# A change to a kernel

A Trainium2 kernel in raw Bass. Each change is traced through the code before it is run; then its result is given, and at the end why.

## The kernel

This version passes the check below. Parts that the changes do not touch are left out, as marked.

~~~python
from contextlib import ExitStack
import concourse.bass as bass
from concourse import mybir
F32 = mybir.dt.float32
F32R = mybir.dt.float32r
F16 = mybir.dt.float16
I32 = mybir.dt.int32
ALU = mybir.AluOpType
ACT = mybir.ActivationFunctionType
AX = mybir.AxisListType
P = 128
LO_SCALE = 4096.0
EPS = 1e-5
def gnn_layer(nc, x, src, dst, etype, ew, W_self, b_self, W_rel, b_rel, ln1_g, ln1_b, ln2_g, ln2_b,
              W1, b1, W2, b2, out):
    N, D = x.shape
    E = src.shape[0]
    R = W_rel.shape[0]
    F = W1.shape[1]
    KD = D // P
    KF = F // P
    NT = -(-N // P)
    NP = NT * P
    ROWS = [min(P, N - c * P) for c in range(NT)]
    SPREAD = 16
    SPANS = [[(0, m)] if m % SPREAD == 0 else [(0, m - m % SPREAD), (m - m % SPREAD, m)] for m in ROWS]
    LOADED = [16 * len(spans) for spans in SPANS]
    EK = N // 5
    ET = E // EK
    EG = 3
    EP = ET // EG
    BW = 16
    BC = BW * R
    NB = NP // BW
    HB = 4
    HC = HB * BC
    HD = HB * BW
    NQ = NB // HB
    SL = 6
    RATE = round(EK * N / E)
    LAG, LEAD = 7, 6
    WINDOW = [(max(0, RATE * j - LAG), min(BW, RATE * j + LEAD)) for j in range(SL)]
    WD = max(hi - lo for lo, hi in WINDOW)
    W0 = [min(lo, BW - WD) for lo, _ in WINDOW]
    WK = WD * R
    RING = 2 * SL
    LATE = 2 * HB
    assert EK * ET == E and EG * EP == ET and R * EK <= 512
    UC = 1024
    EARLY = 3
    FG = [(0, 3 * P), (3 * P, NP - 3 * P)]
    base = nc.sbuf_base + (-nc.sbuf_base) % 64
    def sb(name, shape, dt, kb):
        return nc.alloc_sbuf_tensor_at(name, shape, dt, offset=base + int(kb * 1024))
    wrel_hi = sb("wrel_hi", [P, R, KD, D], F32R, 0)
    wrel_lo = sb("wrel_lo", [P, R, KD, D], F32R, 32)
    wself_hi = sb("wself_hi", [P, KD, D], F32R, 64)
    wself_lo = sb("wself_lo", [P, KD, D], F32R, 72)
    x1T_hi = sb("x1T_hi", [P, KD, NP], F32R, 64)
    x1T_lo = sb("x1T_lo", [P, KD, NP], F32R, 74)
    onehot = sb("onehot", [P, RING, NP], F16, 84)
    wkey = sb("wkey", [P, RING, 2 * WK], F16, 99)
# ... lines 63 to 65 left out
    AT_hi = sb("AT_hi", [P, 2, NT, HC], F32R, 102)
    AT_lo = sb("AT_lo", [P, 2, NT, HC], F32R, 112)
# ... lines 68 to 80 left out
    wkey_3 = sb("wkey_3", [P, SL, 2 * WK], F16, 186.5)
    fields = sb("fields", [P, 4, ET + SL], F32, 191)
    iota_src = sb("iota_src", [P, NP], F16, 193.75)
    zeros = sb("zeros", [P, 64], F16, 195.125)
    ident = sb("ident", [P, P], F32, 195.25)
    ones_r = sb("ones_r", [P, P], F32R, 195.75)
    ones = ones_r[:, :].bitcast(F32)
    key_off = sb("key_off", [P, NB, 4], F32, 196.25)
    SB = 3
    slot = sb("slot", [P, SB, 4, SL], F32, 196.875)
    A_diag = sb("A_diag", [P, HD, R], F32, 197.25)
    brel_sb = sb("brel_sb", [R, D], F32, 198.25)
    tbuf = sb("tbuf", [P, D], F32, 200.25)
    D4 = sb("D4", [R, P], F32, 204.25)
    small = sb("small", [P, 160], F32, 204.75)
    away = sb("away", [P, NP], F16, 205.5)
    f_i32 = sb("f_i32", [P, NB + 8], I32, 206.75)
    raw = sb("raw", [EP, 4, EG * EK], I32, 102)
    TF = sb("TF", [EP, 4, EG * EK], F32, 108)
    w16 = sb("w16", [EP, EG * EK], F16, 114)
    iota_blk = sb("iota_blk", [P, NB], F32, 115)
    ind = sb("ind", [EP, EG, NB], F32, 115.25)
    ov = sb("ov", [EP, EG, NB], F32, 116)
# ... lines 104 to 142 left out
    gslot = small[:, 124:128]
    psA = nc.alloc_psum_tensor("psA", [P, NT, 512], F32)
    psG = nc.alloc_psum_tensor("psG", [P, 2, 512], F32)
    psX = nc.alloc_psum_tensor("psX", [P, 512], F32)
    ctx = ExitStack()
    with ctx:
        def sem(name):
            return ctx.enter_context(nc.semaphore(name))
# ... lines 151 to 153 left out
        consts_in = sem("consts_in")
# ... lines 155 to 183 left out
        hT_a = sem("hT_a")
        hT_b = sem("hT_b")
        self_ps = sem("self_ps")
        turned = sem("turned")
        xpad = sem("xpad")
        self_ev = sem("self_ev")
        gath = sem("gath")
        oh_act = sem("oh_act")
        away_in = sem("away_in")
        keq_in = sem("keq_in")
        blk_in = sem("blk_in")
        blk_used = sem("blk_used")
        gen_in = sem("gen_in")
        gen_m = sem("gen_m")
        gen_used = sem("gen_used")
        A_ps = sem("A_ps")
        A_lo_ev = sem("A_lo_ev")
        A_ev = sem("A_ev")
        AT_a = sem("AT_a")
        AT_b = sem("AT_b")
        D_m = sem("D_m")
        G_ps = sem("G_ps")
        G_a = sem("G_a")
        G_b = sem("G_b")
        D_ps = sem("D_ps")
        D_ev = sem("D_ev")
        deg_ps = sem("deg_ps")
        deg_m = sem("deg_m")
        deg_ev = sem("deg_ev")
        W_ps = sem("W_ps")
        t_out = sem("t_out")
        ln1_s = sem("ln1_s")
        ln1_v = sem("ln1_v")
        ln1_r = sem("ln1_r")
        ln1_n = sem("ln1_n")
# ... lines 219 to 222 left out
        xT_b = sem("xT_b")
# ... lines 224 to 242 left out
        U_SELF, U_REL = 2, 2 + 2 * R
# ... lines 244 to 249 left out
        NU = len(units)
        def stage_view(u):
            v = stage[:, u % 3, :]
            return v if U_REL <= u < U_W1 else v.rearrange("p (k n) -> p k n", k=2)
        def ring(b):
            i = b % 2 if b < LATE else (b - LATE) % 3
            if i == 2:
                return onehot_3[:, :, :], wkey_3[:, :, :]
            return onehot[:, i * SL:(i + 1) * SL, :], wkey[:, i * SL:(i + 1) * SL, :]
        def ring_free(eng, b):
            if b >= LATE + 3:
                eng.wait_ge(blk_used, b - 2)
            elif b == LATE + 2:
                eng.wait_ge(*split(U_REL - 1))
                eng.wait_ge(*split(U_REL - 2))
                eng.wait_ge(*split(1))
            elif b >= 2:
                eng.wait_ge(blk_used, b - 1)
        LAST_3 = max(b for b in range(LATE, NB) if (b - LATE) % 3 == 2)
        DVE_UNITS = [1] + list(range(U_REL, U_W1))
        POOL_UNITS = [u for u in range(NU) if u not in DVE_UNITS]
        def split(u):
            if u in DVE_UNITS:
                return w_lo_dve, DVE_UNITS.index(u) + 1
            return w_lo, POOL_UNITS.index(u) + 1
        def f32(ap):
            return ap.bitcast(F32)
        def G_banks(q):
            return (psG if q < NQ - 1 else psA[:, 0:2, :])[:, :, :].rearrange("p b (k n) -> p (b k) n", k=2)
        def U_bank(i):
            return psA[:, (i + 2) % NT, :]
        def self_bank(c):
            return [psX[:, :], psG[:, 1, :]][c % 2]
        def ybank(c):
            return [psG[:, 0, :], psG[:, 1, :], psX[:, :]][c % 3]
        def low_part(eng, u):
            eng.wait_ge(w_hi, u + 1)
            done = split(u)[0]
            eng.tensor_tensor(units[u][2], stage_view(u), f32(units[u][1]), ALU.subtract).then_inc(done, 1)
        def ln1_pool(c):
            g, pool, m = nc.gpsimd, nc.gpsimd, ROWS[c]
            pool.wait_ge(ln1_v, c + 1)
            g.tensor_scalar(ve1[0:m], mv1[0:m, 1:2], EPS, None, ALU.add).then_inc(ln1_s, 1)
            pool.wait_ge(ln1_s, 2 * c + 1)
            g.tensor_tensor(rs1[0:m], ve1[0:m], mhalf[0:m, 0:1], ALU.pow).then_inc(ln1_r, 1)
            pool.wait_ge(xhat_in, c + 1)
            g.tensor_tensor(tbuf[0:m, :], tbuf[0:m, :], g1_bc[0:m, :], ALU.mult).then_inc(ln1_s, 1)
            pool.wait_ge(ln1_s, 2 * c + 2)
            g.tensor_tensor(x1[0:m, c, :], tbuf[0:m, :], b1_bc[0:m, :], ALU.add).then_inc(x1_in, 1)
        def ln1_act(c):
            a, m = nc.scalar, ROWS[c]
            a.wait_ge(ln1_n, c + 1)
            a.activation(tbuf[0:m, :], tbuf[0:m, :], ACT.Identity, scale=rs1[0:m], bias=nm1[0:m]).then_inc(xhat_in, 1)
        def turn_act(c):
            a, m = nc.scalar, ROWS[c]
            a.wait_ge(xT_ps, c + 1)
            a.copy(x1T_hi[:, :, c * P:c * P + m],
                   psX[:, :].rearrange("p (k m) -> p k m", k=KD)[:, :, 0:m]).then_inc(xT_a, 1)
        @block.sync
        def _(sp):
            sp.dma_start(raw[:, 1, :], dst.rearrange("(p e) -> p e", p=EP)).then_inc(dst_in, 16)
            sp.dma_start(raw[:, 2, :], etype.rearrange("(p e) -> p e", p=EP)).then_inc(edges_in, 16)
            for c in range(NT):
                for p0, p1 in SPANS[c]:
                    sp.dma_start(h32[p0:p1, c, :], x[c * P + p0:c * P + p1, :]).then_inc(x_in[c], 16)
            for u in range(NU):
                if u == 3:
                    for buf, vec in ((bself_bc, b_self), (g1_bc, ln1_g), (b1_bc, ln1_b)):
                        row = vec.rearrange("(a d) -> a d", a=1)
                        sp.dma_start(buf[:, :], row.broadcast_to([P, D])).then_inc(consts_in, 16)
                    sp.dma_start(brel_sb[:, :], b_rel).then_inc(consts_in, 16)
                    with nc.allow_non_contiguous_dma("bias by partition"):
                        sp.dma_start(bf1, b1.rearrange("(f p) -> p f", p=P)).then_inc(consts_in, 16)
                if u >= 3:
                    sp.wait_ge(*split(u - 3))
                if u == U_REL:
                    sp.wait_ge(blk_used, LAST_3 + 1)
                sp.dma_start(stage_view(u), units[u][0]).then_inc(stage_in[u % 3], 16)
            sp.wait_ge(W_ps, NT)
            for c in range(NT):
                for p0, p1 in SPANS[c]:
                    sp.dma_start(x_again[p0:p1, c, :], x[c * P + p0:c * P + p1, :]).then_inc(late_in, 16)
            for buf, v in ((g2_bc, ln2_g), (b2_bc, ln2_b), (bf2_bc, b2)):
                sp.dma_start(buf[:, :], v.rearrange("(a d) -> a d", a=1).broadcast_to([P, D])).then_inc(late_in, 16)
            for c in range(NT):
                sp.wait_ge(y_out, c + 1)
                for p0, p1 in SPANS[c]:
                    sp.dma_start(out[c * P + p0:c * P + p1, :], ybuf[p0:p1, c % 2, :]).then_inc(out_done[c % 2], 16)
            for i in range(2):
                sp.wait_ge(out_done[i], sum(LOADED[c] for c in range(i, NT, 2)))
        @block.gpsimd
        def _(pool):
            chain = [0]
            def link(ins):
                chain[0] += 1
                ins.then_inc(pchain, 1)
                pool.wait_ge(pchain, chain[0])
            g = nc.gpsimd
            g.iota(iota_blk[:, :], [[BW, NB]], base=0, channel_multiplier=0, allow_small_or_imprecise_dtypes=True)
            g.iota(negt, [[-1, EG]], base=0, channel_multiplier=-EG, allow_small_or_imprecise_dtypes=True)
            g.memset(mhalf, -0.5)
            g.memset(ones[:, :], 1.0).then_inc(blk_iotas, 1)
            g.iota(iota_src[:, :], [[1, NP]], base=0, channel_multiplier=0, allow_small_or_imprecise_dtypes=True)
            for j in range(SL):
                g.iota(iota_win[:, j, :], [[1, WK]], base=W0[j] * R, channel_multiplier=0,
                       allow_small_or_imprecise_dtypes=True)
            link(g.memset(key_off[:, :, :], 0.0))
            g.iota(key_off[:, :, 1], [[BC, NB]], base=0, channel_multiplier=0, allow_small_or_imprecise_dtypes=True)
            link(g.memset(ident[:, :], 0.0))
            g.affine_select(out=ident[:, :], in_=ident[:, :], compare_op=ALU.not_equal, fill=1.0, base=0,
                            pattern=[[-1, P]], channel_multiplier=1)
            g.memset(zeros[:, :], 0.0).then_inc(iotas, 1)
            pool.wait_ge(xstat, 1)
            link(g.tensor_scalar(var_e, mv[:, :, 1], EPS, None, ALU.add))
            g.tensor_tensor(rstd, var_e, mhalf, ALU.pow).then_inc(xrstd, 1)
            pool.wait_ge(xnmr, 1)
            low_part(pool, 0)
            pool.wait_ge(consts_in, 16 * 5)
            for c in range(NT):
                m = ROWS[c]
                pool.wait_ge(h_act, c + 1)
                g.tensor_tensor(x1[0:m, c, :], h32[0:m, c, :], bself_bc[0:m, :], ALU.add).then_inc(h_bs, 1)
            for c in range(NT):
                m = ROWS[c]
                pool.wait_ge(h_his, c + 1)
                g.tensor_tensor(h_lo[0:m, c, :], h32[0:m, c, :], f32(h_hi[0:m, c, :]), ALU.subtract).then_inc(h_los, 1)
            for u in range(U_SELF, U_REL):
                if u == U_REL - 2:
                    pool.wait_ge(self_ps, NT)
                low_part(pool, u)
            for c in range(NT):
                ln1_pool(c)
            pool.wait_ge(W_ps, NT)
            for u in range(U_W1, NU):
                low_part(pool, u)
            pool.wait_ge(late_in, sum(LOADED) + 16 * 3)
            for c in range(NT):
                m = ROWS[c]
                pool.wait_ge(xT_ps, c + 1)
                g.tensor_tensor(x_again[0:m, c, :], x_again[0:m, c, :], b2_bc[0:m, :], ALU.add)
                g.tensor_tensor(x1[0:m, c, :], x1[0:m, c, :], bf2_bc[0:m, :], ALU.add).then_inc(x1b, 1)
            for c in range(NT):
                m, b = ROWS[c], c % 2
                pool.wait_ge(ln2_v, c + 1)
                link(g.tensor_scalar(ve2[0:m, b:b + 1], mv2[0:m, b, 1:2], EPS, None, ALU.add))
                g.tensor_tensor(rs2[0:m, b:b + 1], ve2[0:m, b:b + 1], mhalf[0:m, 0:1], ALU.pow).then_inc(ln2_r, 1)
        @block.scalar
        def _(act):
            a = nc.scalar
            act.dma_start(raw[:, 3, :], ew.bitcast(I32).rearrange("(p e) -> p e", p=EP)).then_inc(edges_in, 16)
            act.dma_start(raw[:, 0, :], src.rearrange("(p e) -> p e", p=EP)).then_inc(edges_in, 16)
            def high_part(u):
                act.wait_ge(stage_in[u % 3], 16 * (u // 3 + 1))
                if u == U_REL:
                    act.wait_ge(blk_used, NB)
                if u == U_W1:
                    act.wait_ge(G_ps, 2 * NQ)
                a.copy(units[u][1], stage_view(u)).then_inc(w_hi, 1)
            act.wait_ge(blk_iotas, 1)
            a.activation(nm1, ones[:, 0:1], ACT.Relu).then_inc(table_in, 1)
            act.wait_ge(edges_in, 16 * 3)
            a.copy(w16[:, :], raw[:, 3, :].bitcast(F32)).then_inc(w_high_in, 1)
            act.wait_ge(w_high_in, 1)
            a.copy(TF[:, 2, :], w16[:, :]).then_inc(w_high_in, 1)
            a.copy(TF[:, 0, :], raw[:, 0, :]).then_inc(srcs, 1)
            high_part(0)
            high_part(1)
            act.wait_ge(xnmr, 1)
            def h_of(c):
                m = ROWS[c]
                a.activation(h32[0:m, c, :], h32[0:m, c, :], ACT.Relu, scale=rstd[0:m, c:c + 1],
                             bias=nmr[0:m, c:c + 1]).then_inc(h_act, 1)
            def h_high(c):
                a.copy(h_hi[0:ROWS[c], c, :], h32[0:ROWS[c], c, :]).then_inc(h_his, 1)
            def hT_high(c):
                m = ROWS[c]
                act.wait_ge(hT_ps, c + 1)
                if c >= 2:
                    act.wait_ge(self_ps, c - 1)
                a.copy(hT[c % 2][:, 0, :, 0:m],
                       psG[:, 0, :].rearrange("p (k m) -> p k m", k=KD)[:, :, 0:m]).then_inc(hT_a, 1)
            def onehot_last(b):
                act.wait_ge(gath, b + 1)
                if b == 0:
                    act.wait_ge(iotas, 1)
                ring_free(act, b)
                if b >= 1:
                    act.wait_ge(oh_act, b)
                a.activation(away[0:EK, :], iota_src[0:EK, :], ACT.Abs, scale=-1.0,
                             bias=slot[0:EK, b % SB, 0, SL - 1:SL]).then_inc(away_in, 1)
                act.wait_ge(away_in, b + 1)
                a.activation(ring(b)[0][0:EK, SL - 1, :], away[0:EK, :], ACT.Relu, scale=-1.0,
                             bias=ones[0:EK, 0:1]).then_inc(oh_act, 1)
            h_of(0)
            h_of(1)
            hT_high(0)
            for c in range(2, NT):
                h_of(c)
            hT_high(1)
            onehot_last(0)
            onehot_last(1)
            high_part(U_SELF)
            act.wait_ge(h_act, NT)
            for c in range(NT):
                h_high(c)
# ... lines 455 to 459 left out
            def A_low_weights(q):
                act.wait_ge(A_ps, q + 1)
                if q >= 1:
                    act.wait_ge(AT_b, q)
                a.mul(A32[:, :, :], psA[:, :, HC:2 * HC], 1.0 / LO_SCALE).then_inc(A_lo_ev, 1)
            def A_high(q):
                act.wait_ge(A_ev, q + 1)
                if q >= 2:
                    act.wait_ge(G_ps, 2 * (q - 1))
                a.copy(AT_hi[:, q % 2, :, :], A32[:, :, :]).then_inc(AT_a, 1)
            def G_high(q, banks):
                act.wait_ge(G_ps, 2 * q + banks[-1] + 1)
                if q == 0:
                    act.wait_ge(h_bs, NT)
                    act.wait_ge(h_los, NT)
                    act.wait_ge(self_ps, NT)
                if q % 2 == 0 and q >= 2:
                    act.wait_ge(W_ps, q // 2)
                h, k0, k1 = q % 2, 2 * banks[0], 2 * banks[-1] + 2
                a.copy(G_hi[:, k0:k1, :, h * HD:(h + 1) * HD],
                       G_banks(q)[:, k0:k1, :].rearrange("p k (d r) -> p k r d", r=R)).then_inc(G_a, len(banks))
# ... lines 481 to 523 left out
            for g0, n in FG:
                for f in range(KF):
                    if i == NT:
                        turn_act(NT - 1)
                    act.wait_ge(U_ps, i + 1)
                    if i >= 2:
                        act.wait_ge(U_b, i - 1)
                    a.activation(u32[:, i % 2, 0:n], U_bank(i)[:, 0:n], ACT.Gelu,
                                 bias=bf1[:, f:f + 1]).then_inc(U_g, 1)
# ... lines 533 to 536 left out
        def _(dve):
            v = nc.vector
            chain = [0]
            def link(ins):
                chain[0] += 1
                ins.then_inc(dchain, 1)
                dve.wait_ge(dchain, chain[0])
            def firsts(q):
                return [dve.value_load(f_i32[0:1, HB * q + i:HB * q + i + 1], min_val=0, max_val=ET)
                        for i in range(HB)]
# ... lines 547 to 554 left out
            dve.wait_ge(fcnt, 1)
            v.tensor_copy(f_i32[:, 0:NB], psX[:, 0:NB]).then_inc(first_in, 1)
            v.tensor_copy(fcol[:, :], psX[:, 0:NB]).then_inc(first_in, 1)
            v.memset(fields[:, :, ET:ET + SL], -1.0)
            def row_stats(c):
                dve.wait_ge(x_in[c], LOADED[c])
                return v.bn_stats(stats[0:ROWS[c], c, :], h32[0:ROWS[c], c, :])
# ... lines 562 to 566 left out
            link(v.tensor_tensor(TF[:, 3, :], raw[:, 3, :].bitcast(F32), TF[:, 2, :], ALU.subtract))
            v.tensor_scalar(TF[:, 3, :], TF[:, 3, :], LO_SCALE, None, ALU.mult).then_inc(efields, 1)
            for c in range(1, NT):
                i = row_stats(c)
# ... lines 571 to 584 left out
            v.scalar_tensor_tensor(out=nmr, in0=mv[:, :, 0], scalar=-1.0, in1=rstd, op0=ALU.mult,
                                   op1=ALU.mult).then_inc(xnmr, 1)
            def pick(b, first):
                if b >= SB:
                    dve.wait_ge(oh_act, b - SB + 1)
                off = key_off[0:EK, b, :].unsqueeze(2).broadcast_to([EK, 4, SL])
                v.tensor_tensor(slot[0:EK, b % SB, :, :], fields[0:EK, :, bass.ds(first, SL)], off,
                                ALU.subtract).then_inc(gath, 1)
            def build(b):
                dve.wait_ge(gath, b + 1)
                f = slot[0:EK, b % SB, :, :]
                v.tensor_tensor(keq[0:EK, b % 2, :, :], iota_win[0:EK, :, :],
                                f[:, 1, :].unsqueeze(2).broadcast_to([EK, SL, WK]), ALU.is_equal).then_inc(keq_in, 1)
                ring_free(dve, b)
                if (b + 1) % HB:
                    pick(b + 1, r[(b + 1) % HB])
                oh, wk = ring(b)
                for j in range(SL - 1):
                    v.tensor_scalar(oh[0:EK, j, :], iota_src[0:EK, :], f[:, 0, j:j + 1], None, ALU.is_equal)
                dve.wait_ge(keq_in, b + 1)
                v.tensor_tensor(wk[0:EK, :, :].rearrange("e s (h n) -> e s h n", h=2),
                                keq[0:EK, b % 2, :, :].unsqueeze(2).broadcast_to([EK, SL, 2, WK]),
                                f[:, 2:4, :].rearrange("e h s -> e s h").unsqueeze(3).broadcast_to([EK, SL, 2, WK]),
                                ALU.mult).then_inc(blk_in, 1)
            def low_A(q):
                dve.wait_ge(AT_a, q + 1)
                if q >= 2:
                    dve.wait_ge(G_ps, 2 * (q - 1))
                v.tensor_tensor(AT_lo[:, q % 2, :, :], A32[:, :, :], f32(AT_hi[:, q % 2, :, :]),
                                ALU.subtract).then_inc(AT_b, 1)
            def evac_A(q):
                dve.wait_ge(A_lo_ev, q + 1)
                v.tensor_tensor(A32[:, :, :], psA[:, :, 0:HC], A32[:, :, :], ALU.add).then_inc(A_ev, 1)
            def evac_G(q, banks):
                h, k0, k1 = q % 2, 2 * banks[0], 2 * banks[-1] + 2
                dve.wait_ge(G_a, 2 * q + banks[-1] + 1)
                v.tensor_tensor(G_lo[:, k0:k1, :, h * HD:(h + 1) * HD],
                                G_banks(q)[:, k0:k1, :].rearrange("p k (d r) -> p k r d", r=R),
                                f32(G_hi[:, k0:k1, :, h * HD:(h + 1) * HD]), ALU.subtract).then_inc(G_b, len(banks))
            def evac_D(q):
                h = q % 2
                dve.wait_ge(D_ps, q + 1)
                v.tensor_tensor(A_diag[0:R, :, :], psX[0:R, 0:HC].rearrange("p (d r) -> p d r", r=R),
                                ident[0:R, 0:R].unsqueeze(1).broadcast_to([R, HD, R]), ALU.mult).then_inc(D_m, 1)
                if q % 2 == 0 and q >= 2:
                    dve.wait_ge(W_ps, q // 2)
                dve.wait_ge(D_m, q + 1)
                v.tensor_reduce(D4[:, h * HD:(h + 1) * HD], A_diag[0:R, :, :], AX.X, ALU.add).then_inc(D_ev, 1)
            def inv_deg(c):
                m = ROWS[c]
                dve.wait_ge(deg_ps, c + 1)
                v.tensor_scalar(rdeg[0:m, c:c + 1], psG[0:m, 0, 0:1], 1.0, None, ALU.max).then_inc(deg_m, 1)
                dve.wait_ge(deg_m, c + 1)
                v.reciprocal(rdeg[0:m, c:c + 1], rdeg[0:m, c:c + 1]).then_inc(deg_ev, 1)
            def ln1_a(c):
                m = ROWS[c]
                dve.wait_ge(W_ps, c + 1)
                dve.wait_ge(deg_ev, c + 1)
                if c >= 1:
                    dve.wait_ge(x1_in, c)
                v.scalar_tensor_tensor(out=tbuf[0:m, :], in0=psX[0:m, :], scalar=rdeg[0:m, c:c + 1],
                                       in1=x1[0:m, c, :], op0=ALU.mult, op1=ALU.add).then_inc(t_out, 1)
                dve.wait_ge(t_out, 2 * c + 1)
                v.bn_stats(st1[0:m], tbuf[0:m, :]).then_inc(t_out, 1)
                dve.wait_ge(t_out, 2 * c + 2)
                v.bn_aggr(mv1[0:m], st1[0:m]).then_inc(ln1_v, 1)
            def ln1_b(c):
                m = ROWS[c]
                dve.wait_ge(ln1_r, c + 1)
                v.scalar_tensor_tensor(out=nm1[0:m], in0=mv1[0:m, 0:1], scalar=-1.0, in1=rs1[0:m],
                                       op0=ALU.mult, op1=ALU.mult).then_inc(ln1_n, 1)
            def turn_low(c):
                m = ROWS[c]
                dve.wait_ge(xT_a, c + 1)
                v.tensor_tensor(x1T_lo[:, :, c * P:c * P + m],
                                psX[:, :].rearrange("p (k m) -> p k m", k=KD)[:, :, 0:m],
                                f32(x1T_hi[:, :, c * P:c * P + m]), ALU.subtract).then_inc(xT_b, 1)
            def general(q):
                with dve.If(flag > 0):
                    dve.wait_ge(blk_used, HB * (q + 1))
                    with dve.Fori(0, ET) as t:
                        v.tensor_copy(gslot[0:EK, :], fields[0:EK, :, bass.ds(t, 1)].squeeze(2)).then_inc(gen_m, 1)
                        dve.wait_ge(gen_m, t * 2 + (q * ET * 2 + 1))
                        v.tensor_scalar(gslot[0:EK, 1:2], gslot[0:EK, 1:2], float(q * HC), None,
                                        ALU.subtract).then_inc(gen_m, 1)
                        dve.wait_ge(gen_m, t * 2 + (q * ET * 2 + 2))
                        v.tensor_scalar(onehot[0:EK, 0, :], iota_src[0:EK, :], gslot[0:EK, 0:1], None, ALU.is_equal)
                        for part in range(2):
                            i = v.tensor_scalar(gkey[0:EK, part * HC:(part + 1) * HC], iota_src[0:EK, 0:HC],
                                                gslot[0:EK, 1:2], gslot[0:EK, 2 + part:3 + part],
                                                ALU.is_equal, ALU.mult)
                        i.then_inc(gen_in, 1)
                        dve.wait_ge(gen_used, t + (q * ET + 1))
            def self_low(c):
                m = ROWS[c]
                dve.wait_ge(hT_a, c + 1)
                v.tensor_tensor(hT[c % 2][:, 1, :, 0:m], psG[:, 0, :].rearrange("p (k m) -> p k m", k=KD)[:, :, 0:m],
                                f32(hT[c % 2][:, 0, :, 0:m]), ALU.subtract).then_inc(hT_b, 1)
            def self_add(c):
                m = ROWS[c]
                dve.wait_ge(self_ps, c + 1)
                dve.wait_ge(h_bs, c + 1)
                v.tensor_tensor(x1[0:m, c, :], self_bank(c)[0:m], x1[0:m, c, :], ALU.add).then_inc(self_ev, 1)
            dve.wait_ge(eT, 1)
            for b in range(2):
# ... lines 690 to 711 left out
            link(v.scalar_tensor_tensor(out=miss[:, 2, :, :], in0=from_min[:, :, :], scalar=LAG + 0.5, in1=ov[:, :, :],
                                        op0=ALU.is_gt, op1=ALU.mult))
            v.tensor_reduce(vsum, miss[:, :, :, :].rearrange("p a g b -> p (a g b)"), AX.X, ALU.add).then_inc(viol, 1)
            dve.wait_ge(vcnt, 1)
            v.tensor_copy(f_i32[:, NB:NB + 1], psG[:, 0, 0:1]).then_inc(regs_in, 1)
            dve.wait_ge(regs_in, 1)
            flag = dve.value_load(f_i32[0:1, NB:NB + 1], min_val=0, max_val=1 << 20)
# ... lines 719 to 741 left out
            v.memset(f32(x1T_hi[:, :, N:NP]), 0.0)
            v.memset(f32(x1T_lo[:, :, N:NP]), 0.0).then_inc(xpad, 1)
            general(1)
            for q in range(NQ):
                c, b = q // 2, HB * (q + 2)
                after, more = q + 1 < NQ, q + 2 < NQ
                if q % 2 == 0:
                    if more:
                        build(b)
                    evac_G(q, [0])
                    evac_A(q + 1)
                    if more:
                        build(b + 1)
                        following = firsts(q + 3)
                    if q >= 2:
                        turn_low(c - 1)
                    evac_G(q, [1])
                    low_A(q + 1)
                    evac_D(q)
                    if more:
                        build(b + 2)
                else:
                    evac_D(q)
                    evac_G(q, [0, 1])
                    if more:
                        build(b)
                        evac_A(q + 1)
                        build(b + 1)
                        if q + 3 < NQ:
                            following = firsts(q + 3)
                        inv_deg(c)
                        low_A(q + 1)
# ... lines 774 to 808 left out
            for c in range(NT):
# ... lines 810 to 816 left out
                v.scalar_tensor_tensor(out=t2buf[0:m, b, :], in0=t2buf[0:m, b, :], scalar=mv2[0:m, b, 0:1],
                                       in1=g2_bc[0:m, :], op0=ALU.subtract, op1=ALU.mult).then_inc(y_g, 1)
                dve.wait_ge(y_g, c + 1)
                dve.wait_ge(ln2_r, c + 1)
                if c >= 2:
                    dve.wait_ge(out_done[b], 16 * (c // 2))
                v.scalar_tensor_tensor(out=ybuf[0:m, b, :], in0=t2buf[0:m, b, :], scalar=rs2[0:m, b:b + 1],
                                       in1=x_again[0:m, c, :], op0=ALU.mult, op1=ALU.add).then_inc(y_out, 1)
        @block.tensor
        def _(pe):
            def mm(o, l, r, start, stop=False):
                return nc.tensor.matmul(o, l, r, start=start, stop=stop, skip_group_check=True)
            pe.wait_ge(blk_iotas, 1)
# ... lines 830 to 842 left out
            def turn_h(c):
                m = ROWS[c]
                pe.wait_ge(h_act, c + 1)
                if c >= 1:
                    pe.wait_ge(hT_b, c)
                for k in range(KD):
                    i = nc.tensor.transpose(psG[:, 0, k * P:k * P + m], h32[0:m, c, k * P:(k + 1) * P],
                                            ident[0:m, 0:m])
                i.then_inc(hT_ps, 1)
# ... lines 852 to 864 left out
            def build(q, blocks):
                for i in blocks:
                    b = HB * q + i
                    pe.wait_ge(blk_in, b + 1)
                    pe.wait_ge(oh_act, b + 1)
                    for j in range(SL):
                        oh, wk = ring(b)
                        lo, hi = WINDOW[j]
                        c0, c1 = (i * BW + lo) * R, (i * BW + hi) * R
                        keys = wk[0:EK, j, :].rearrange("e (h n) -> e h n", h=2)
                        keys = keys[:, :, (lo - W0[j]) * R:(hi - W0[j]) * R]
                        for t in range(NT):
                            o = psA[:, t, :].rearrange("p (h n) -> p h n", h=2)[:, :, c0:c1]
                            last = mm(o, oh[0:EK, j, t * P:(t + 1) * P], keys,
                                      i == 0 and j == 0, i == HB - 1 and j == SL - 1)
                    last.then_inc(blk_used, 1)
            def finish_A(q):
                with pe.If(flag > 0):
                    pe.wait_ge(gen_in, q * ET + 1)
                    general_tile(True).then_inc(gen_used, 1)
                    with pe.Fori(1, ET) as t:
                        pe.wait_ge(gen_in, t + (q * ET + 1))
                        general_tile(False).then_inc(gen_used, 1)
                mm(psA[0:64, NT - 1, 0:2], zeros[:, :], zeros[:, 0:2], False, True).then_inc(A_ps, 1)
            def general_tile(start):
                for t in range(NT):
                    i = mm(psA[:, t, :], onehot[0:EK, 0, t * P:(t + 1) * P], gkey[0:EK], start)
                return i
            def G_hi_A(q, k):
                if 1 <= q < NQ - 1:
                    pe.wait_ge(G_b, 2 * (q - 1) + k // 2 + 1)
                pe.wait_ge(AT_a, q + 1)
                o = G_banks(q)[:, k, :]
                for s in range(NT):
                    m = ROWS[s]
                    mm(o, h_hi[0:m, s, k * P:(k + 1) * P], AT_hi[0:m, q % 2, s, :], k % 2 == 0 and s == 0)
                    mm(o, h_lo[0:m, s, k * P:(k + 1) * P], AT_hi[0:m, q % 2, s, :], False)
            def G_lo_A(q, k):
                pe.wait_ge(AT_b, q + 1)
                o = G_banks(q)[:, k, :]
                for s in range(NT):
                    m = ROWS[s]
                    last = mm(o, h_hi[0:m, s, k * P:(k + 1) * P], AT_lo[0:m, q % 2, s, :], False, s == NT - 1)
                if k % 2 == 1:
                    last.then_inc(G_ps, 1)
            def degrees(q):
                pe.wait_ge(AT_b, q + 1)
                if q >= 1:
                    pe.wait_ge(D_ev, q)
                for s in range(NT):
                    m = ROWS[s]
                    mm(psX[:, 0:HC], ones_r[0:m, :], AT_hi[0:m, q % 2, s, :], s == 0)
                    i = mm(psX[:, 0:HC], ones_r[0:m, :], AT_lo[0:m, q % 2, s, :], False, s == NT - 1)
                i.then_inc(D_ps, 1)
            def turn_x1(c):
                m = ROWS[c]
                pe.wait_ge(x1_in, c + 1)
                for k in range(KD):
                    i = nc.tensor.transpose(psX[:, k * P:k * P + m], x1[0:m, c, k * P:(k + 1) * P], ident[0:m, 0:m])
                i.then_inc(xT_ps, 1)
            def ffn1_hi(i, group, tiles, start):
                g0, n = group
                f, o = i % KF, U_bank(i)[:, 0:n]
                for k in tiles:
                    w = W1_hi[:, k, f * P:(f + 1) * P]
                    mm(o, w, x1T_hi[:, k, g0:g0 + n], start and k == 0)
                    mm(o, w, x1T_lo[:, k, g0:g0 + n], False)
            def rel_product(c):
                m = ROWS[c]
                pe.wait_ge(D_ev, 2 * c + 2)
                mm(psX[0:m, :], D4[:, 0:m], brel_sb[:, :], True)
                pe.wait_ge(G_a, 4 * c + 4)
                for r in range(R):
                    if c == 0:
                        pe.wait_ge(*split(U_SELF + 2 * r + 1))
                    for k in range(KD):
                        mm(psX[0:m, :], G_hi[:, k, r, 0:m], wrel_hi[:, r, k, :], False)
                        mm(psX[0:m, :], G_hi[:, k, r, 0:m], wrel_lo[:, r, k, :], False)
                pe.wait_ge(G_b, 4 * c + 4)
                mm(psG[0:m, 0, 0:1], D4[:, 0:m], ones[0:R, 0:1], True, True).then_inc(deg_ps, 1)
                for r in range(R):
                    for k in range(KD):
                        i = mm(psX[0:m, :], G_lo[:, k, r, 0:m], wrel_hi[:, r, k, :], False,
                               r == R - 1 and k == KD - 1)
                i.then_inc(W_ps, 1)
            turn_h(0)
            turn_h(1)
            self_product(0)
            for i in range(HB):
                build(0, range(i, i + 1))
                if i == 0:
                    pe.wait_ge(viol, 1)
                    pe.wait_ge(hT_b, 2)
                    mm(psG[:, 0, 0:1], ones[0:EP, :], vsum, True, True).then_inc(vcnt, 1)
                    pe.wait_ge(regs_in, 1)
                    flag = pe.value_load(f_i32[0:1, NB:NB + 1], min_val=0, max_val=1 << 20)
# ... lines 961 to 966 left out
            for q in range(NQ):
                c, after = q // 2, q + 1 < NQ
                pe.wait_ge(A_ev, q + 1)
                if q % 2 == 0:
# ... lines 971 to 982 left out
                    for k in range(2, KD):
                        G_hi_A(q, k)
                        G_lo_A(q, k)
                        if k == 2 and q >= 2:
                            turn_x1(c - 1)
                else:
                    if after:
                        build(q + 1, range(0, 1))
                    for k in range(0, 2):
                        G_hi_A(q, k)
                    if after:
                        build(q + 1, range(1, 2))
                    if q >= 3:
                        pe.wait_ge(xT_b, c)
                    degrees(q - 1)
                    for k in range(2, KD):
                        G_hi_A(q, k)
                    for k in range(KD):
                        G_lo_A(q, k)
                    degrees(q)
                    if after:
                        build(q + 1, range(2, 4))
                        finish_A(q + 1)
                    else:
                        pe.wait_ge(w_hi, U_REL + KD - 1)
                        for f in range(EARLY):
                            ffn1_hi(f, FG[0], range(0, KD - 1), True)
                    rel_product(c)
            i = 0
            for g in range(len(FG)):
                if g == 1:
                    pe.wait_ge(xT_b, NT)
                    pe.wait_ge(xpad, 1)
                for f in range(KF):
# ... lines 1017 to 1045 left out
_INS = ["x", "src", "dst", "edge_type_4", "edge_weight", "L0_gnn_W_self", "L0_gnn_b_self", "L0_gnn_W_rel",
        "L0_gnn_b_rel", "L0_gnn_ln1_g", "L0_gnn_ln1_b", "L0_gnn_ln2_g", "L0_gnn_ln2_b", "L0_gnn_W_ffn1",
        "L0_gnn_b_ffn1", "L0_gnn_W_ffn2", "L0_gnn_b_ffn2"]
def kernel(**inputs):
# ... lines 1050 to 1054 left out
    for name in _INS:
        a = np.ascontiguousarray(inputs[name])
        arrays[f"in_{name}"] = a
        args.append(nc.dram_tensor(f"in_{name}", a.shape, mybir.dt.from_np(a.dtype), kind="ExternalInput").ap())
    shape = inputs["x"].shape
    args.append(nc.dram_tensor("out_0", shape, F32, kind="ExternalOutput").ap())
# ... lines 1061 to 1064 left out
~~~

## The check

Each version is built for the chip and then run in the instruction-level simulator with its race detector on. The run must end, and the outputs must be finite and agree with the reference within bounds. A version can fail by a data race, a semaphore race, a deadlock, NaN or inf, wrong values, a read of memory that it has not written, or a refusal by the build. The simulator fills memory that was never written with NaN and refuses most reads of bytes that still belong to an earlier tile.

## Change 1, to the kernel above

~~~diff
--- before.py
+++ after.py
@@ -47,6 +47,10 @@
     LATE = 2 * HB
     assert EK * ET == E and EG * EP == ET and R * EK <= 512
     UC = 1024
+    OW = N + 1
+    OS = OW + 1
+    SUMS = OS - 1 - (NT - 1) * P
+    assert OW % 2 == 0 and OS <= NP
     EARLY = 3
     FG = [(0, 3 * P), (3 * P, NP - 3 * P)]
     base = nc.sbuf_base + (-nc.sbuf_base) % 64
@@ -88,10 +92,9 @@
     key_off = sb("key_off", [P, NB, 4], F32, 196.25)
     SB = 3
     slot = sb("slot", [P, SB, 4, SL], F32, 196.875)
-    A_diag = sb("A_diag", [P, HD, R], F32, 197.25)
-    brel_sb = sb("brel_sb", [R, D], F32, 198.25)
+    D8 = sb("D8", [2 * R, 2, P], F32, 197.25)
+    brel_sb = sb("brel_sb", [2 * R, D], F32, 198.25)
     tbuf = sb("tbuf", [P, D], F32, 200.25)
-    D4 = sb("D4", [R, P], F32, 204.25)
     small = sb("small", [P, 160], F32, 204.75)
     away = sb("away", [P, NP], F16, 205.5)
     f_i32 = sb("f_i32", [P, NB + 8], I32, 206.75)
@@ -190,6 +193,7 @@
         gath = sem("gath")
         oh_act = sem("oh_act")
         away_in = sem("away_in")
+        third = sem("third")
         keq_in = sem("keq_in")
         blk_in = sem("blk_in")
         blk_used = sem("blk_used")
@@ -201,12 +205,10 @@
         A_ev = sem("A_ev")
         AT_a = sem("AT_a")
         AT_b = sem("AT_b")
-        D_m = sem("D_m")
         G_ps = sem("G_ps")
         G_a = sem("G_a")
         G_b = sem("G_b")
-        D_ps = sem("D_ps")
-        D_ev = sem("D_ev")
+        D_in = [sem(f"D_in{i}") for i in range(2)]
         deg_ps = sem("deg_ps")
         deg_m = sem("deg_m")
         deg_ev = sem("deg_ev")
@@ -312,12 +314,31 @@
             for c in range(NT):
                 for p0, p1 in SPANS[c]:
                     sp.dma_start(h32[p0:p1, c, :], x[c * P + p0:c * P + p1, :]).then_inc(x_in[c], 16)
+            def sums_by_relation(q):
+                if q >= 4:
+                    sp.wait_ge(W_ps, q // 2 - 1)
+                sp.wait_ge(AT_a, q + 1)
+                sp.wait_ge(AT_b, q + 1)
+                with nc.allow_non_contiguous_dma("one row to one partition by relation"):
+                    for part, half in enumerate((AT_hi, AT_lo)):
+                        row = f32(half[SUMS:SUMS + 1, q % 2, NT - 1, :]).rearrange("p (d r) -> p r d", r=R)
+                        for r in range(R):
+                            k = part * R + r
+                            sp.dma_start(D8[k:k + 1, q // 2 % 2, q % 2 * HD:(q % 2 + 1) * HD],
+                                         row[:, r, :]).then_inc(D_in[q % 2], 16)
             for u in range(NU):
+                if u == U_REL:
+                    for q in range(NQ - 2):
+                        sums_by_relation(q)
+                if u == U_REL + 2:
+                    for q in range(NQ - 2, NQ):
+                        sums_by_relation(q)
                 if u == 3:
                     for buf, vec in ((bself_bc, b_self), (g1_bc, ln1_g), (b1_bc, ln1_b)):
                         row = vec.rearrange("(a d) -> a d", a=1)
                         sp.dma_start(buf[:, :], row.broadcast_to([P, D])).then_inc(consts_in, 16)
-                    sp.dma_start(brel_sb[:, :], b_rel).then_inc(consts_in, 16)
+                    for part in range(2):
+                        sp.dma_start(brel_sb[part * R:(part + 1) * R, :], b_rel).then_inc(consts_in, 16)
                     with nc.allow_non_contiguous_dma("bias by partition"):
                         sp.dma_start(bf1, b1.rearrange("(f p) -> p f", p=P)).then_inc(consts_in, 16)
                 if u >= 3:
@@ -358,13 +379,15 @@
             link(g.memset(ident[:, :], 0.0))
             g.affine_select(out=ident[:, :], in_=ident[:, :], compare_op=ALU.not_equal, fill=1.0, base=0,
                             pattern=[[-1, P]], channel_multiplier=1)
+            link(g.memset(onehot[:, :, OW:NP], 0.0))
+            g.memset(onehot[:, :, OS - 1:OS], 1.0)
             g.memset(zeros[:, :], 0.0).then_inc(iotas, 1)
             pool.wait_ge(xstat, 1)
             link(g.tensor_scalar(var_e, mv[:, :, 1], EPS, None, ALU.add))
             g.tensor_tensor(rstd, var_e, mhalf, ALU.pow).then_inc(xrstd, 1)
             pool.wait_ge(xnmr, 1)
             low_part(pool, 0)
-            pool.wait_ge(consts_in, 16 * 5)
+            pool.wait_ge(consts_in, 16 * 6)
             for c in range(NT):
                 m = ROWS[c]
                 pool.wait_ge(h_act, c + 1)
@@ -435,10 +458,10 @@
                 ring_free(act, b)
                 if b >= 1:
                     act.wait_ge(oh_act, b)
-                a.activation(away[0:EK, :], iota_src[0:EK, :], ACT.Abs, scale=-1.0,
+                a.activation(away[0:EK, 0:OW], iota_src[0:EK, 0:OW], ACT.Abs, scale=-1.0,
                              bias=slot[0:EK, b % SB, 0, SL - 1:SL]).then_inc(away_in, 1)
                 act.wait_ge(away_in, b + 1)
-                a.activation(ring(b)[0][0:EK, SL - 1, :], away[0:EK, :], ACT.Relu, scale=-1.0,
+                a.activation(ring(b)[0][0:EK, SL - 1, 0:OW], away[0:EK, 0:OW], ACT.Relu, scale=-1.0,
                              bias=ones[0:EK, 0:1]).then_inc(oh_act, 1)
             h_of(0)
             h_of(1)
@@ -466,6 +489,7 @@
                 act.wait_ge(A_ev, q + 1)
                 if q >= 2:
                     act.wait_ge(G_ps, 2 * (q - 1))
+                    act.wait_ge(D_in[q % 2], 16 * 2 * R * (q // 2))
                 a.copy(AT_hi[:, q % 2, :, :], A32[:, :, :]).then_inc(AT_a, 1)
             def G_high(q, banks):
                 act.wait_ge(G_ps, 2 * q + banks[-1] + 1)
@@ -599,8 +623,12 @@
                 if (b + 1) % HB:
                     pick(b + 1, r[(b + 1) % HB])
                 oh, wk = ring(b)
+                if b == LATE + 2:
+                    v.memset(oh[0:EK, :, OW:NP], 0.0).then_inc(third, 1)
+                    dve.wait_ge(third, 1)
+                    v.memset(oh[0:EK, :, OS - 1:OS], 1.0)
                 for j in range(SL - 1):
-                    v.tensor_scalar(oh[0:EK, j, :], iota_src[0:EK, :], f[:, 0, j:j + 1], None, ALU.is_equal)
+                    v.tensor_scalar(oh[0:EK, j, 0:OW], iota_src[0:EK, 0:OW], f[:, 0, j:j + 1], None, ALU.is_equal)
                 dve.wait_ge(keq_in, b + 1)
                 v.tensor_tensor(wk[0:EK, :, :].rearrange("e s (h n) -> e s h n", h=2),
                                 keq[0:EK, b % 2, :, :].unsqueeze(2).broadcast_to([EK, SL, 2, WK]),
@@ -610,6 +638,7 @@
                 dve.wait_ge(AT_a, q + 1)
                 if q >= 2:
                     dve.wait_ge(G_ps, 2 * (q - 1))
+                    dve.wait_ge(D_in[q % 2], 16 * 2 * R * (q // 2))
                 v.tensor_tensor(AT_lo[:, q % 2, :, :], A32[:, :, :], f32(AT_hi[:, q % 2, :, :]),
                                 ALU.subtract).then_inc(AT_b, 1)
             def evac_A(q):
@@ -621,15 +650,6 @@
                 v.tensor_tensor(G_lo[:, k0:k1, :, h * HD:(h + 1) * HD],
                                 G_banks(q)[:, k0:k1, :].rearrange("p k (d r) -> p k r d", r=R),
                                 f32(G_hi[:, k0:k1, :, h * HD:(h + 1) * HD]), ALU.subtract).then_inc(G_b, len(banks))
-            def evac_D(q):
-                h = q % 2
-                dve.wait_ge(D_ps, q + 1)
-                v.tensor_tensor(A_diag[0:R, :, :], psX[0:R, 0:HC].rearrange("p (d r) -> p d r", r=R),
-                                ident[0:R, 0:R].unsqueeze(1).broadcast_to([R, HD, R]), ALU.mult).then_inc(D_m, 1)
-                if q % 2 == 0 and q >= 2:
-                    dve.wait_ge(W_ps, q // 2)
-                dve.wait_ge(D_m, q + 1)
-                v.tensor_reduce(D4[:, h * HD:(h + 1) * HD], A_diag[0:R, :, :], AX.X, ALU.add).then_inc(D_ev, 1)
             def inv_deg(c):
                 m = ROWS[c]
                 dve.wait_ge(deg_ps, c + 1)
@@ -668,7 +688,8 @@
                         v.tensor_scalar(gslot[0:EK, 1:2], gslot[0:EK, 1:2], float(q * HC), None,
                                         ALU.subtract).then_inc(gen_m, 1)
                         dve.wait_ge(gen_m, t * 2 + (q * ET * 2 + 2))
-                        v.tensor_scalar(onehot[0:EK, 0, :], iota_src[0:EK, :], gslot[0:EK, 0:1], None, ALU.is_equal)
+                        v.tensor_scalar(onehot[0:EK, 0, 0:OW], iota_src[0:EK, 0:OW], gslot[0:EK, 0:1], None,
+                                        ALU.is_equal)
                         for part in range(2):
                             i = v.tensor_scalar(gkey[0:EK, part * HC:(part + 1) * HC], iota_src[0:EK, 0:HC],
                                                 gslot[0:EK, 1:2], gslot[0:EK, 2 + part:3 + part],
@@ -757,11 +778,9 @@
                         turn_low(c - 1)
                     evac_G(q, [1])
                     low_A(q + 1)
-                    evac_D(q)
                     if more:
                         build(b + 2)
                 else:
-                    evac_D(q)
                     evac_G(q, [0, 1])
                     if more:
                         build(b)
@@ -907,15 +926,6 @@
                     last = mm(o, h_hi[0:m, s, k * P:(k + 1) * P], AT_lo[0:m, q % 2, s, :], False, s == NT - 1)
                 if k % 2 == 1:
                     last.then_inc(G_ps, 1)
-            def degrees(q):
-                pe.wait_ge(AT_b, q + 1)
-                if q >= 1:
-                    pe.wait_ge(D_ev, q)
-                for s in range(NT):
-                    m = ROWS[s]
-                    mm(psX[:, 0:HC], ones_r[0:m, :], AT_hi[0:m, q % 2, s, :], s == 0)
-                    i = mm(psX[:, 0:HC], ones_r[0:m, :], AT_lo[0:m, q % 2, s, :], False, s == NT - 1)
-                i.then_inc(D_ps, 1)
             def turn_x1(c):
                 m = ROWS[c]
                 pe.wait_ge(x1_in, c + 1)
@@ -931,8 +941,11 @@
                     mm(o, w, x1T_lo[:, k, g0:g0 + n], False)
             def rel_product(c):
                 m = ROWS[c]
-                pe.wait_ge(D_ev, 2 * c + 2)
-                mm(psX[0:m, :], D4[:, 0:m], brel_sb[:, :], True)
+                if c >= 1:
+                    pe.wait_ge(xT_b, c)
+                for i in range(2):
+                    pe.wait_ge(D_in[i], 16 * 2 * R * (c + 1))
+                mm(psX[0:m, :], D8[:, c % 2, 0:m], brel_sb[:, :], True)
                 pe.wait_ge(G_a, 4 * c + 4)
                 for r in range(R):
                     if c == 0:
@@ -941,7 +954,7 @@
                         mm(psX[0:m, :], G_hi[:, k, r, 0:m], wrel_hi[:, r, k, :], False)
                         mm(psX[0:m, :], G_hi[:, k, r, 0:m], wrel_lo[:, r, k, :], False)
                 pe.wait_ge(G_b, 4 * c + 4)
-                mm(psG[0:m, 0, 0:1], D4[:, 0:m], ones[0:R, 0:1], True, True).then_inc(deg_ps, 1)
+                mm(psG[0:m, 0, 0:1], D8[:, c % 2, 0:m], ones[0:2 * R, 0:1], True, True).then_inc(deg_ps, 1)
                 for r in range(R):
                     for k in range(KD):
                         i = mm(psX[0:m, :], G_lo[:, k, r, 0:m], wrel_hi[:, r, k, :], False,
@@ -992,14 +1005,10 @@
                         G_hi_A(q, k)
                     if after:
                         build(q + 1, range(1, 2))
-                    if q >= 3:
-                        pe.wait_ge(xT_b, c)
-                    degrees(q - 1)
                     for k in range(2, KD):
                         G_hi_A(q, k)
                     for k in range(KD):
                         G_lo_A(q, k)
-                    degrees(q)
                     if after:
                         build(q + 1, range(2, 4))
                         finish_A(q + 1)
~~~

### Trace

1. The hunks, in order.
- Constants: `OW = N + 1`, `OS = OW + 1`, `SUMS`, and an assert.
- SBUF: `A_diag` and `D4` go. `D8` [2R, 2, P] comes at 197.25, and `brel_sb` grows to 2R partitions.
- Semaphores: `third` and `D_in[0..1]` added; `D_m`, `D_ps`, `D_ev` removed.
- SP: `sums_by_relation`, called at units `U_REL` and `U_REL + 2`; `b_rel` is loaded twice.
- Pool: two memsets of the tail of `onehot`; the `consts_in` wait becomes 96.
- ACT: `away` and the last one-hot are cut to `0:OW`; `A_high` waits on `D_in`.
- DVE: tail memsets at block `LATE + 2`, one-hots cut to `OW`, a `D_in` wait in `low_A`, `evac_D` removed, `general` cut.
- PE: `degrees` removed; `rel_product` reads `D8` and waits on `xT_b` and `D_in`.

2. Sizes. `onehot` fills 84 to 99 KiB: 12 * NP * 2 = 15360, so NP = 640, NT = 5, NB = 40, NQ = 10. `wrel_hi` of 32 KiB fits R = 4, D = 512, KD = 4. HC = 256, HD = 64. The assert needs odd N. N is not printed; 625 fits `EK = N // 5` and is used below. Then OW = 626, OS = 627, SUMS = 626 - 512 = 114, and the last `ROWS` entry is 113. `D8` takes 2*128*4 = 1024 bytes, to 198.25. `brel_sb` keeps 2 KiB per partition.

3. Does partition 114 of the last A tile hold the sum? Column 626 of every one-hot is 1.0, so `mm(o, oh[0:EK, j, t * P:(t + 1) * P], keys, ...)` puts the sum of the windowed keys of all edges there. Each valid edge has one source below N, so this equals the old sum over rows. Padding edges carry -1 and match no key. Column 625 never matches a source; 627 to 639 are zero. `G_hi_A` reads only 113 rows of that tile, so the ones row does not leak into G.

4. Who writes the tails? For slots 0 to 11, Pool writes 0.0, waits through `link`, then writes 1.0; the following `zeros` memset increments `iotas`. Each Q7 core works through its own partitions in order, and completion joins all eight. ACT waits for `iotas` before its first `oh_act`, and PE waits for `oh_act`. For `onehot_3` the first block is 10: `ring_free(dve, b)` precedes the memset, `third` separates the two memsets, and `blk_in` follows on the same DVE queue. ACT writes only columns below 626. The region returns to SP only after `blk_used` 38 (LAST_3 = 37), so blocks 13 to 37 keep the tail. `general` writes only `0:OW`.

5. Layout of `D8`. Keys run as (d r). `row[:, r, :]` has shape [1, 64] with step 4, and the destination is [1, 64] on partition k. Both are fp32, hence no cast on an HWDGE queue, and the non-contiguous permission surrounds the loop. Parts 0 to 3 are high and 4 to 7 low; the duplicated `brel_sb` and `ones[0:2 * R, 0:1]` add them. K = 8 from partition 0 is legal. For c = 4, q = 8 fills columns 0 to 63 and q = 9 columns 64 to 127 of slot 0, before 113 are read.

6. Can one `D_in` wait be met by other DMAs? Each sum set adds 8 * 16 = 128. `rel_product(0)` waits for 128 on both. Sum 2 needs `AT_a` 3, and `A_high(2)` first waits for `D_in[0]` 128. Middle: `A_high(6)` waits for 384, all of q = 0, 2, 4. Last: `A_high(9)` waits for 512 on `D_in[1]`, then `rel_product(4)` for 640. Consecutive sets on one semaphore are never in flight together, so the shared-semaphore hazard in the Trainium skill's "DMA: Bandwidth & Descriptors" does not arise.

7. Is `D8` overwritten early? q = 4 and 5 wait for `W_ps` 1, q = 6 and 7 for 2, q = 8 and 9 for 3. The degree matmul precedes the one that increments `W_ps`, so both reads of the slot are finished.

8. Can the SP placement deadlock early? SP reaches sum 0 after loading unit 9, which needs `split(6)`. `A_high(2)` now needs sum 0. Does ACT take units up to 6 before it? `A_high(2)` waits for `A_ev` 3, and DVE reaches `evac_A(2)` only after `build(10)`, whose `ring_free` needs `split(9)`. The passing order therefore already had those high parts ahead, and no cycle forms.

9. The late end. Unit 10 now waits for sums through q = 7, which need `AT_b` 8 and `W_ps` 2. Unit 12 waits for sums 8 and 9, which need `AT_b` 10 and `W_ps` 3. The printed DVE branch for q = 8 reaches `low_A(9)` without a later unit. PE wants `w_hi` 13 before `rel_product(4)`, and none of these sums needs `W_ps` 5. ACT's exact positions of units 10 to 12 are left out; the printed lines show no cycle.

10. Waits removed with `degrees`. psX was guarded by `xT_b`; `rel_product(c)` now waits for it, and `turn_low(c - 1)` runs at q = 2c, ahead of need. For c = 0, PE has passed `AT_b` 2, issued by DVE in its main loop. The `self_add` calls are left out, yet the old `degrees(0)` relied on only `AT_b` 1. The `W_ps` wait in `evac_D` is not lost for `G_lo`: `G_high` waits for `W_ps` on even q and `evac_G` waits for `G_a`.

11. `consts_in`: 3 + 2 + 1 = 6 DMAs, 96. Pool is the printed waiter. PE inherits it through `h_bs`, `self_add` and `AT_b` before reading `brel_sb`.

12. The new DMA reads of `AT_hi` and `AT_lo` for q = 8 and 9. `A_high` and `low_A` guard only q up to 7. Does a later buffer reuse 102 to 122 KiB? DVE's low parts of units 10 onward used to come after `evac_D(9)`, if issued late; now only PE waits for `D_in` 640. `low_part(10)` waits for `w_hi` 11, which shows nothing about those DMAs. The addresses of the late weights and the position of these calls are left out. Unit `U_W1` waits for `G_ps` 20, and the old `degrees(9)` read AT after that count. The printed lines show no overlap, and anything behind `W_ps` 5 is covered by PE's wait. This stays the main risk.

13. Weighing: values, tails, counts and early waits agree. The riskiest new access is the SP read of `AT_hi[SUMS:SUMS + 1, q % 2, NT - 1, :]`, closed for q up to 7 by `act.wait_ge(D_in[q % 2], 16 * 2 * R * (q // 2))` with its twin in `low_A`; for q = 8 and 9 PE's `D_in` wait covers only what stands behind `W_ps` 5. The forecast is a pass; a data race over a late reuse of the AT bytes would be the likeliest failure.

Verdict before the run: it passes the check (chance of passing: 66 in 100).

### Result

The version passed the check. It also gave the right result on a Trainium2 chip.

## Why change 1 passed

A near version failed with a data race:

~~~text
RaceCondition: Single-core race (core 0)
WRITE(AT_hi_60) without proper synchronization with prior op READ(AT_hi_60) that updates D_in to 16, but this WRITE only waited on D_in >= 0. The prior op is SDMA packets on HWDGE queue of SP (qSPDynamicHW) engines 0,1,2,3,4,5,6,7,8,9,10,11,12,13,14,15 (#24 on engine 0).
Prior Instruction I-150 :  SP DMACopy wait:S[AT_b]>=1 out=[dt.float32@D8_84_set:[[256, 1], [1, 64], [1, 1]]] in=[dt.float32@AT_hi_60_set+292864:[[2560, 1], [4, 64], [1, 1]]] queue=qSPDynamicHW mode=Copy oob_is_err=True cce_op=AluOpType.bypass single_packet=False ant_dge_precooked=False  update:S[D_in]+=16
[cut]
~~~

From that version to this one:

~~~diff
--- before.py
+++ after.py
@@ -209,5 +209,5 @@
         G_a = sem("G_a")
         G_b = sem("G_b")
-        D_in = sem("D_in")
+        D_in = [sem(f"D_in{i}") for i in range(2)]
         deg_ps = sem("deg_ps")
         deg_m = sem("deg_m")
@@ -326,5 +326,5 @@
                             k = part * R + r
                             sp.dma_start(D8[k:k + 1, q // 2 % 2, q % 2 * HD:(q % 2 + 1) * HD],
-                                         row[:, r, :]).then_inc(D_in, 16)
+                                         row[:, r, :]).then_inc(D_in[q % 2], 16)
             for u in range(NU):
                 if u == U_REL:
@@ -490,4 +490,5 @@
                 if q >= 2:
                     act.wait_ge(G_ps, 2 * (q - 1))
+                    act.wait_ge(D_in[q % 2], 16 * 2 * R * (q // 2))
                 a.copy(AT_hi[:, q % 2, :, :], A32[:, :, :]).then_inc(AT_a, 1)
             def G_high(q, banks):
@@ -638,4 +639,5 @@
                 if q >= 2:
                     dve.wait_ge(G_ps, 2 * (q - 1))
+                    dve.wait_ge(D_in[q % 2], 16 * 2 * R * (q // 2))
                 v.tensor_tensor(AT_lo[:, q % 2, :, :], A32[:, :, :], f32(AT_hi[:, q % 2, :, :]),
                                 ALU.subtract).then_inc(AT_b, 1)
@@ -942,5 +944,6 @@
                 if c >= 1:
                     pe.wait_ge(xT_b, c)
-                pe.wait_ge(D_in, 16 * 2 * R * (2 * c + 2))
+                for i in range(2):
+                    pe.wait_ge(D_in[i], 16 * 2 * R * (c + 1))
                 mm(psX[0:m, :], D8[:, c % 2, 0:m], brel_sb[:, :], True)
                 pe.wait_ge(G_a, 4 * c + 4)
~~~

The weak place is reuse of the two parity slots of `AT_hi` and `AT_lo`, which SP's DMAs now read. `A_high(2)` overwrites the slot that sum 0 reads. Its wait `G_ps` 2 covers only PE's product reads. In the old kernel, the degree reads were covered by `evac_D`, whose `D_ps` wait came before `evac_A(2)` on DVE. That wait is removed here. The new guard is `act.wait_ge(D_in[q % 2], 16 * 2 * R * (q // 2))`, with its twin in `low_A`. For q = 2 it asks 128, which is all eight DMAs of sum 0.

The near version lacks both waits, and its message names this pair: a WRITE of `AT_hi` that "only waited on D_in >= 0" against an SP read behind `AT_b` 1. The offset 292864 is 114 * 2560 + 1024, so partition 114, parity 0, tile 4, which is the first sum. With both waits missing, the `AT_lo` write of `low_A(2)` likely has the same race.

The split by parity makes the count exact. On one semaphore, sums 0 and 1 could be in flight together, and a mix of their increments could reach 128. That a wait on a DMA's semaphore shows the DMA done only at its full count comes from the Trainium skill's "DMA: Bandwidth & Descriptors"; the message names the missing wait on `D_in` for this pair.

The trace in hindsight. The forecast was right. Step 6 decided it: 128, 384, 512 and 640 all recount, and step 13 names the line whose absence broke the near version. The message confirms step 2's N = 625, R = 4 and SUMS = 114.

Step 10 is false in "relied on only AT_b 1": before `degrees(0)`, PE had also passed `AT_a` 2 and `G_b` 1 in `G_hi_A(1, k)`.

Step 11 rested on unseen `self_add` calls. A printed chain exists: `h_bs` NT, `G_a`, `G_b`, then PE.

Steps 9 and 12 rested on left-out positions and addresses. The pass settles, for the simulator, the feared late cycle and the late reuse of AT bytes.

To carry over. When a read of a double-buffered tile moves from a compute engine to DMAs, check that each overwriter is ordered, by its own wait or through another engine's, after the full completion of that slot's DMAs, and that the count it rests on cannot be filled by the other slot's DMAs.
